# A change to a kernel

A Trainium2 kernel in Tile for eight cores. Each change is traced through the code before it is run; then its result is given, and at the end why.

## The inputs

From the reference program:

~~~python
kernel_name = 'mk_sandwich_d1_jaxref_r8_4c7486'
_drawn_inputs = setup_float32
def setup_float32(seed: int=0):
    np.random.seed(seed)
    _w = jnp.asarray
    def _L0_attn_setup():
        import jax, jax.numpy as jnp
        import numpy as np
        Bsz, L, D, N = (2, 256, 128, 16)
        LN_EPS = 1e-05
        key = jax.random.key(0)
        ks = jax.random.split(key, 5)
        A_log = -jnp.broadcast_to(jnp.log(jnp.arange(1, N + 1, dtype=jnp.float32))[None, :], (D, N))
        return {'x': jax.random.normal(ks[0], (Bsz, L, D), jnp.float32), 'W_dt': jax.random.normal(ks[1], (D, D), jnp.float32) * 0.02, 'b_dt': jnp.zeros((D,), jnp.float32), 'W_B': jax.random.normal(ks[2], (N, D), jnp.float32) * 0.02, 'W_C': jax.random.normal(ks[3], (N, D), jnp.float32) * 0.02, 'D_param': jnp.ones((D,), jnp.float32), 'A_log': A_log, 'gamma': jnp.ones((D,), jnp.float32), 'beta': jnp.zeros((D,), jnp.float32)}
    _L0_attn_in = _L0_attn_setup()
    def _L0_ffn_setup():
        import jax, jax.numpy as jnp
        import numpy as np
        B, S, D, H, E = (2, 256, 128, 512, 8)
        TOP_K = 2
        key = jax.random.key(0)
        ks = jax.random.split(key, 5)
        scale = 0.02
        return {'x': jax.random.normal(ks[0], (B, S, D), dtype=jnp.float32), 'gate_w': jax.random.normal(ks[1], (D, E), dtype=jnp.float32) * scale, 'gate_b': jnp.zeros((E,), dtype=jnp.float32), 'w1': jax.random.normal(ks[2], (E, D, H), dtype=jnp.float32) * scale, 'b1': jnp.zeros((E, H), dtype=jnp.float32), 'w2': jax.random.normal(ks[3], (E, H, D), dtype=jnp.float32) * scale, 'b2': jnp.zeros((E, D), dtype=jnp.float32)}
    _L0_ffn_in = _L0_ffn_setup()
    _d = {'L0_attn_x': _L0_attn_in['x'], 'L0_attn_W_dt': _L0_attn_in['W_dt'], 'L0_attn_b_dt': _L0_attn_in['b_dt'], 'L0_attn_W_B': _L0_attn_in['W_B'], 'L0_attn_W_C': _L0_attn_in['W_C'], 'L0_attn_D_param': _L0_attn_in['D_param'], 'L0_attn_A_log': _L0_attn_in['A_log'], 'L0_attn_gamma': _L0_attn_in['gamma'], 'L0_attn_beta': _L0_attn_in['beta'], 'L0_ffn_gate_w': _L0_ffn_in['gate_w'], 'L0_ffn_gate_b': _L0_ffn_in['gate_b'], 'L0_ffn_w1': _L0_ffn_in['w1'], 'L0_ffn_b1': _L0_ffn_in['b1'], 'L0_ffn_w2': _L0_ffn_in['w2'], 'L0_ffn_b2': _L0_ffn_in['b2']}
    _x0 = _d['L0_attn_x']
    _d['L0_attn_x'] = jax.random.normal(jax.random.fold_in(jax.random.key(0), 1), (8, 512, 128), dtype=_x0.dtype)
    del _x0
    return _d
def setup_float32(seed=0):
    import zlib
    import numpy as np
    out = dict(_drawn_inputs(seed))
    spreads = {'L0_attn_b_dt': (0.0, 0.1),
     'L0_attn_D_param': (1.0, 0.2),
     'L0_attn_gamma': (1.0, 0.2),
     'L0_attn_beta': (0.0, 0.1),
     'L0_ffn_gate_b': (0.0, 0.1),
     'L0_ffn_b1': (0.0, 0.1),
     'L0_ffn_b2': (0.0, 0.1)}
    factors = {}
    for name, (base, spread) in spreads.items():
        noise = np.random.default_rng([zlib.crc32(name.encode()), seed]).standard_normal(out[name].shape)
        drawn = base * np.exp(spread * noise) if base else spread * noise
        out[name] = jnp.asarray(drawn.astype(out[name].dtype))
    for name, factor in factors.items():
        out[name] = (out[name] * factor).astype(out[name].dtype)
    return out
def setup_inputs():
    return {k: jnp.asarray(v).astype(jnp.bfloat16) for k, v in setup_float32(0).items()}
~~~

## The kernel

This version passes the check below.

~~~python
from concourse import mybir
import concourse.bass as bass
from concourse.masks import make_identity
from concourse.kernels.custom_comms.mesh import tile_mesh_allgather_device
A = mybir.AluOpType
F = mybir.ActivationFunctionType
f32 = mybir.dt.float32
bf = mybir.dt.bfloat16
P = 128
NCH = 4
NS = 16
NE = 8
HT = 4
EPS = 1e-5
GROUPS = [list(range(8))]
def input_shard_spec():
    return {"L0_attn_x": (("core_a", "core_b", "hbm"), None, None)}
def kernel(tc, ins, outs):
    nc = tc.nc
    V, S, G, T = nc.vector, nc.scalar, nc.gpsimd, nc.tensor
    x = ins["L0_attn_x"]
    out = outs[0]
    cscr = nc.dram_tensor("c_scratch", [NCH, NS, P], bf)
    with tc.sbuf_pool(name="const", bufs=1) as cp, tc.sbuf_pool(name="work", bufs=2) as wp, \
            tc.psum_pool(name="psA", bufs=2) as pA, tc.psum_pool(name="psB", bufs=1) as pB:
        S.preload_act_table_set("natural_log_exp_and_others")
        xt = cp.tile([P, NCH, P], bf, name="xt")
        nc.sync.dma_start(out=xt[:], in_=x[0].rearrange("(c p) d -> p c d", p=P))
        wdt = cp.tile([P, P], bf, name="wdt")
        nc.scalar.dma_start(out=wdt[:], in_=ins["L0_attn_W_dt"][:, :])
        wbc = cp.tile([2 * NS, P], bf, name="wbc")
        nc.scalar.dma_start(out=wbc[0:NS, :], in_=ins["L0_attn_W_B"][:, :])
        nc.scalar.dma_start(out=wbc[NS:2 * NS, :], in_=ins["L0_attn_W_C"][:, :])
        vecs_b = cp.tile([P, 4], bf, name="vecs_b")
        with nc.allow_non_contiguous_dma(reason="per-partition parameter columns"):
            for i, k in enumerate(("L0_attn_gamma", "L0_attn_beta", "L0_attn_b_dt")):
                nc.sync.dma_start(out=vecs_b[:, i:i + 1], in_=ins[k].rearrange("(d o) -> d o", o=1))
        alog_b = cp.tile([P, NS], bf, name="alog_b")
        nc.sync.dma_start(out=alog_b[:], in_=ins["L0_attn_A_log"][:, :])
        dbc = cp.tile([P, P], bf, name="dbc")
        nc.scalar.dma_start(out=dbc[:], in_=ins["L0_attn_D_param"][:].unsqueeze(0).to_broadcast([P, P]))
        gw_b = cp.tile([P, NE], bf, name="gw_b")
        gr_b = cp.tile([P, NE], bf, name="gr_b")
        nc.sync.dma_start(out=gr_b[:], in_=ins["L0_ffn_gate_w"][0:1, :].to_broadcast([P, NE]))
        nc.sync.dma_start(out=gw_b[0:1, :], in_=ins["L0_ffn_gate_b"][:].unsqueeze(0))
        nc.sync.dma_start(out=gw_b[1:P, :], in_=ins["L0_ffn_gate_w"][1:P, :])
        w1r = cp.tile([P, NE, 512], bf, name="w1r")
        w1b = cp.tile([P, NE, 512], bf, name="w1b")
        w1 = cp.tile([P, NE, 512], bf, name="w1")
        nc.scalar.dma_start(out=w1r[0:1, :, :], in_=ins["L0_ffn_b1"][:, :].unsqueeze(0))
        nc.scalar.dma_start(out=w1r[1:P, :, :], in_=ins["L0_ffn_w1"][:, 1:P, :].rearrange("e d h -> d e h"))
        nc.sync.dma_start(out=w1b[:], in_=ins["L0_ffn_w1"][:, 0, :].unsqueeze(0).to_broadcast([P, NE, 512]))
        w2 = cp.tile([P, NE, HT, P], bf, name="w2")
        nc.sync.dma_start(out=w2[:], in_=ins["L0_ffn_w2"].rearrange("e (p k) d -> p e k d", k=HT))
        b2 = cp.tile([1, NE * P], bf, name="b2")
        nc.scalar.dma_start(out=b2[:], in_=ins["L0_ffn_b2"].rearrange("e d -> (e d)").unsqueeze(0))
        idf = cp.tile([P, P], f32, name="idf")
        make_identity(nc, idf[:])
        idb = cp.tile([P, P], bf, name="idb")
        V.tensor_copy(idb[:], idf[:])
        ones = cp.tile([1, P], bf, name="ones")
        V.memset(ones[:], 1.0)
        epsc = cp.tile([P, 2], f32, name="epsc")
        V.memset(epsc[:, 0:1], EPS)
        V.memset(epsc[:, 1:2], EPS * EPS)
        vecs = cp.tile([P, 4], f32, name="vecs")
        V.tensor_copy(vecs[:, 0:3], vecs_b[:, 0:3])
        gamma, beta, bdt = vecs[:, 0:1], vecs[:, 1:2], vecs[:, 2:3]
        acol = cp.tile([P, NS], f32, name="acol")
        S.activation(acol[:], alog_b[:], F.Exp)
        V.tensor_scalar(acol[:], acol[:], -1.0, None, A.mult)
        gw = cp.tile([P, NE], f32, name="gw")
        V.memset(gr_b[0:1, :], 0.0)
        V.tensor_tensor(gw[:], gw_b[:], gr_b[:], A.subtract)
        V.memset(w1b[0:1, :, :], 0.0)
        wdtT = cp.tile([P, P], bf, name="wdtT")
        pt = pA.tile([P, P], bf, name="pt", tag="misc")
        T.transpose(pt[:], wdt[:], idb[:])
        S.copy(wdtT[:], pt[:])
        wbcT = cp.tile([P, 2 * NS], bf, name="wbcT")
        pt2 = pA.tile([P, 2 * NS], bf, name="pt2", tag="misc")
        T.transpose(pt2[:], wbc[:], idb[0:2 * NS, 0:2 * NS])
        S.copy(wbcT[:], pt2[:])
        st = cp.tile([P, NCH, 6], f32, name="st")
        mv = cp.tile([P, NCH, 2], f32, name="mv")
        for c in range(NCH):
            V.bn_stats(out=st[:, c, :], in_=xt[:, c, :])
            V.bn_aggr(out=mv[:, c, :], in_=st[:, c, :])
        lnv = cp.tile([P, 2, NCH], f32, name="lnv")
        S.activation(lnv[:, 0, :], mv[:, :, 1], F.Ln, bias=epsc[:, 0:1])
        S.activation(lnv[:, 1, :], mv[:, :, 1], F.Ln, bias=epsc[:, 1:2], scale=1.0 + EPS)
        rs = cp.tile([P, 2, NCH], f32, name="rs")
        S.activation(rs[:], lnv[:], F.Exp, scale=-0.5)
        nb = cp.tile([P, 2, NCH], f32, name="nb")
        for i in range(2):
            V.scalar_tensor_tensor(nb[:, i, :], mv[:, :, 0], -1.0, rs[:, i, :], A.mult, A.mult)
        xh = cp.tile([P, NCH, P], bf, name="xh")
        ptx = pA.tile([P, NCH, P], bf, name="ptx", tag="misc")
        for c in range(NCH):
            V.tensor_scalar(xh[:, c, :], xt[:, c, :], rs[:, 1, c:c + 1], nb[:, 1, c:c + 1], A.mult, A.add)
            T.transpose(ptx[:, c, :], xh[:, c, :], idb[:])
        xnT = cp.tile([P, NCH * P], bf, name="xnT")
        S.activation(xnT[:], ptx[:].rearrange("p c t -> p (c t)"), F.Identity, scale=gamma, bias=beta)
        pdt = pA.tile([P, 512], f32, name="pdt", tag="misc")
        T.matmul(pdt[:], lhsT=wdtT[:], rhs=xnT[:], start=True, stop=True)
        pB_ = pA.tile([P, NCH, NS], f32, name="pB_", tag="misc")
        for c in range(NCH):
            T.matmul(pB_[:, c, :], lhsT=xnT[:, c * P:(c + 1) * P], rhs=wbcT[:, 0:NS], start=True, stop=True)
        bsc = cp.tile([P, NCH, NS], f32, name="bsc")
        pC_ = pA.tile([NS, 512], f32, name="pC_", tag="misc")
        T.matmul(pC_[:], lhsT=wbcT[:, NS:2 * NS], rhs=xnT[:], start=True, stop=True)
        spa = cp.tile([P, 512], f32, name="spa")
        S.activation(spa[:], pdt[:], F.Abs, bias=bdt)
        S.activation(spa[:], spa[:], F.Exp, scale=-1.0)
        S.activation(spa[:], spa[:], F.Ln, bias=1.0)
        spr = cp.tile([P, 512], f32, name="spr")
        V.tensor_scalar(spr[:], pdt[:], bdt, 0.0, A.add, A.max)
        dtT = cp.tile([P, 512], f32, name="dtT")
        V.tensor_tensor(dtT[:], spr[:], spa[:], A.add)
        V.tensor_copy(bsc[:], pB_[:])
        csb = cp.tile([NS, 512], bf, name="csb")
        V.tensor_copy(csb[:], pC_[:])
        nc.sync.dma_start(out=cscr[:, :, :].rearrange("c n t -> n c t"), in_=csb[:].rearrange("n (c t) -> n c t", c=NCH))
        uT = cp.tile([P, 512], bf, name="uT")
        V.tensor_tensor(uT[:], dtT[:], xnT[:], A.mult)
        ptu = pA.tile([P, NCH, P], bf, name="ptu", tag="misc")
        for c in range(NCH):
            T.transpose(ptu[:, c, :], uT[:, c * P:(c + 1) * P], idb[:])
        u = cp.tile([P, NCH, P], bf, name="u")
        S.copy(u[:], ptu[:])
        cb = []
        for c in range(NCH):
            t_ = wp.tile([P, NS, P], bf, name=f"cb{c}", tag="cb")
            nc.sync.dma_start(out=t_[:], in_=cscr[c, :, :].unsqueeze(0).to_broadcast([P, NS, P]))
            cb.append(t_)
        yD = cp.tile([P, NCH, P], f32, name="yD")
        for c in range(NCH):
            G.tensor_scalar(yD[:, c, :], xt[:, c, :], rs[:, 0, c:c + 1], nb[:, 0, c:c + 1], A.mult, A.add)
            G.tensor_tensor(yD[:, c, :], yD[:, c, :], dbc[:], A.mult)
        def ln_coefs(src, tag):
            s6 = wp.tile([P, 6], f32, name="s6" + tag, tag="s6" + tag)
            m2 = wp.tile([P, 2], f32, name="m2" + tag, tag="m2" + tag)
            V.bn_stats(out=s6[:], in_=src)
            V.bn_aggr(out=m2[:], in_=s6[:])
            l = wp.tile([P, 3], f32, name="l" + tag, tag="l" + tag)
            S.activation(l[:, 0:1], m2[:, 1:2], F.Ln, bias=epsc[:, 0:1])
            S.activation(l[:, 1:2], l[:, 0:1], F.Exp, scale=-0.5)
            V.scalar_tensor_tensor(l[:, 2:3], m2[:, 0:1], -1.0, l[:, 1:2], A.mult, A.mult)
            return l[:, 1:2], l[:, 2:3]
        hprev = None
        for c in range(NCH):
            adt = wp.tile([P, NS, P], f32, name="adt")
            dg = wp.tile([P, NS, P], bf, name="dg")
            for n in range(NS):
                eng = V if c == 0 else G
                eng.tensor_scalar(adt[:, n, :], dtT[:, c * P:(c + 1) * P], acol[:, n:n + 1], 1.0, A.mult, A.mult)
                G.tensor_scalar(dg[:, n, :], idb[:], bsc[:, c, n:n + 1], 1.0, A.mult, A.mult)
            a = wp.tile([P, NS, P], bf, name="a")
            for g in range(2):
                S.activation(a[:, 8 * g:8 * g + 8, :], adt[:, 8 * g:8 * g + 8, :], F.Exp)
            if c > 0:
                car = wp.tile([P, NS], bf, name="car")
                G.tensor_tensor(car[:], a[:, :, 0], hprev[:, :, P - 1], A.mult)
            G.memset(a[:, :, 0:1], 0.0)
            h = wp.tile([P, NS, P], bf, name="h")
            ch = wp.tile([P, NS, P], bf, name="ch")
            for g in range(4):
                bx = pA.tile([P, 4, P], f32, name="bx")
                T.matmul(bx[:], lhsT=u[:, c, :], rhs=dg[:, 4 * g:4 * g + 4, :], start=True, stop=(c == 0), skip_group_check=True)
                if c > 0:
                    T.matmul(bx[:, :, 0], lhsT=idb[:], rhs=car[:, 4 * g:4 * g + 4], start=False, stop=True, skip_group_check=True)
                V.tensor_tensor_scan(out=h[:, 4 * g:4 * g + 4, :].rearrange("p n t -> p (n t)"),
                                     data0=a[:, 4 * g:4 * g + 4, :].rearrange("p n t -> p (n t)"),
                                     data1=bx[:].rearrange("p n t -> p (n t)"), initial=0.0, op0=A.mult, op1=A.add)
            for g in range(2):
                sl = slice(8 * g, 8 * g + 8)
                V.tensor_tensor(ch[:, sl, :], h[:, sl, :], cb[c][:, sl, :], A.mult)
            hprev = h
            yp = pA.tile([P, P], f32, name="yp", tag="misc")
            for n in range(NS):
                T.matmul(yp[:], lhsT=ch[:, n, :], rhs=idb[:], start=(n == 0), stop=(n == NS - 1))
            y = wp.tile([P, P], f32, name="y")
            V.tensor_tensor(y[:], yp[:], yD[:, c, :], A.add)
            r, b = ln_coefs(y[:], "a")
            yn = wp.tile([P, P], f32, name="yn")
            S.activation(yn[:], y[:], F.Identity, scale=r, bias=b)
            x1 = wp.tile([P, P], f32, name="x1")
            V.tensor_tensor(x1[:], yn[:], xt[:, c, :], A.add)
            r, b = ln_coefs(x1[:], "b")
            xn2 = wp.tile([P, P], f32, name="xn2")
            S.activation(xn2[:], x1[:], F.Identity, scale=r, bias=b)
            V.memset(xn2[:, 0:1], 1.0)
            pxt = pA.tile([P, P], f32, name="pxt", tag="misc")
            T.transpose(pxt[:], xn2[:], idf[:])
            xT = wp.tile([P, P], bf, name="xT")
            S.copy(xT[:], pxt[:])
            xTf = wp.tile([P, P], f32, name="xTf")
            V.tensor_copy(xTf[:], pxt[:])
            pl = pA.tile([P, NE], f32, name="pl", tag="misc")
            T.matmul(pl[:], lhsT=xTf[:], rhs=gw[:], start=True, stop=True)
            lg = wp.tile([P, NE], f32, name="lg")
            V.tensor_copy(lg[:], pl[:])
            mx = wp.tile([P, 8], f32, name="mx")
            V.max(out=mx[:], in_=lg[:])
            nmx = wp.tile([P, 1], f32, name="nmx")
            V.tensor_scalar(nmx[:], mx[:, 0:1], -1.0, None, A.mult)
            ex = wp.tile([P, NE], f32, name="ex")
            sm = wp.tile([P, 2], f32, name="sm")
            S.activation(ex[:], lg[:], F.Exp, bias=nmx[:], accum_out=sm[:, 0:1])
            V.reciprocal(out=sm[:, 1:2], in_=sm[:, 0:1])
            gt = wp.tile([P, NE], f32, name="gt")
            V.tensor_scalar(gt[:], lg[:], mx[:, 1:2], sm[:, 1:2], A.is_ge, A.mult)
            V.tensor_tensor(gt[:], gt[:], ex[:], A.mult)
            eo = pB.tile([P, NE, P], f32, name="eo")
            for k in range(2):
                T.matmul(eo[:, 4 * k:4 * k + 4, :], lhsT=ones[:], rhs=b2[:, 512 * k:512 * k + 512], start=True, stop=False, skip_group_check=True)
            for e in range(NE):
                if c == 0:
                    G.tensor_tensor(w1[:, e, :], w1r[:, e, :], w1b[:, e, :], A.subtract)
                hp = pA.tile([P, HT, P], f32, name="hp")
                for k in range(HT):
                    T.matmul(hp[:, k, :], lhsT=w1[:, e, k::HT], rhs=xT[:], start=True, stop=True)
                hs = wp.tile([P, HT, P], bf, name="hs", bufs=4)
                S.activation(hs[:], hp[:], F.Relu)
                for k in range(HT):
                    T.matmul(eo[:, e, :], lhsT=hs[:, k, :], rhs=w2[:, e, k, :], start=False, stop=(k == HT - 1), skip_group_check=True)
            eg = wp.tile([P, NE, P], bf, name="eg")
            V.tensor_tensor(eg[:], eo[:], gt[:].unsqueeze(2).to_broadcast([P, NE, P]), A.mult)
            z = pA.tile([P, P], f32, name="z", tag="misc")
            for e in range(NE):
                T.matmul(z[:], lhsT=idb[:], rhs=eg[:, e, :], start=(e == 0), stop=(e == NE - 1))
            r, b = ln_coefs(z[:], "c")
            zn = wp.tile([P, P], f32, name="zn")
            S.activation(zn[:], z[:], F.Identity, scale=r, bias=b)
            ob = wp.tile([P, P], bf, name="ob")
            V.tensor_tensor(ob[:], zn[:], x1[:], A.add)
            ev = wp.tile([P, 8, P], bf, name="ev")
            tile_mesh_allgather_device(tc, ev[:], ob[:], "R p f -> S p R f", replica_groups=GROUPS)
            nc.sync.dma_start(out=out[:, c * P:(c + 1) * P, :].rearrange("r p d -> p r d"), in_=ev[:])
~~~

## The check

Each version is built for the chip and then run in the instruction-level simulator with its race detector on. The run must end, and the outputs must be finite and agree with the reference within bounds. A version can fail by a data race, a semaphore race, a deadlock, NaN or inf, wrong values, a read of memory that it has not written, or a refusal by the build. The simulator fills memory that was never written with NaN and refuses most reads of bytes that still belong to an earlier tile. Tile gives a tile its slot at its first write; tiles of one tag take their slots in the order in which the code first writes them, while other ready work may be reordered; a deadlock over slots is found when the kernel is built.

## Change 1, to the kernel above

~~~diff
--- before.py
+++ after.py
@@ -6,234 +6,410 @@
 F = mybir.ActivationFunctionType
 f32 = mybir.dt.float32
 bf = mybir.dt.bfloat16
+hf = mybir.dt.float16
 P = 128
-NCH = 4
+L = 512
 NS = 16
 NE = 8
 HT = 4
 EPS = 1e-5
 GROUPS = [list(range(8))]
+CHUNKS = [(0, 128), (128, 256), (384, 128)]
+PE_B = 8
 def input_shard_spec():
     return {"L0_attn_x": (("core_a", "core_b", "hbm"), None, None)}
+def adv(gen, k=1):
+    for _ in range(k):
+        if next(gen, gen) is gen:
+            return
+def run(gen):
+    for _ in gen:
+        pass
+def chain(*gens):
+    for g in gens:
+        yield from g
 def kernel(tc, ins, outs):
+    with tc.sbuf_pool(name="const", bufs=1) as cp, tc.sbuf_pool(name="work", bufs=2) as wp, \
+            tc.psum_pool(name="ps", bufs=1) as pp, tc.manual_schedule():
+        body(tc, ins, outs, cp, wp, pp)
+def body(tc, ins, outs, cp, wp, pp):
     nc = tc.nc
     V, S, G, T = nc.vector, nc.scalar, nc.gpsimd, nc.tensor
     x = ins["L0_attn_x"]
     out = outs[0]
-    cscr = nc.dram_tensor("c_scratch", [NCH, NS, P], bf)
-    with tc.sbuf_pool(name="const", bufs=1) as cp, tc.sbuf_pool(name="work", bufs=2) as wp, \
-            tc.psum_pool(name="psA", bufs=2) as pA, tc.psum_pool(name="psB", bufs=1) as pB:
-        S.preload_act_table_set("natural_log_exp_and_others")
-        xt = cp.tile([P, NCH, P], bf, name="xt")
-        nc.sync.dma_start(out=xt[:], in_=x[0].rearrange("(c p) d -> p c d", p=P))
-        wdt = cp.tile([P, P], bf, name="wdt")
-        nc.scalar.dma_start(out=wdt[:], in_=ins["L0_attn_W_dt"][:, :])
-        wbc = cp.tile([2 * NS, P], bf, name="wbc")
-        nc.scalar.dma_start(out=wbc[0:NS, :], in_=ins["L0_attn_W_B"][:, :])
-        nc.scalar.dma_start(out=wbc[NS:2 * NS, :], in_=ins["L0_attn_W_C"][:, :])
-        vecs_b = cp.tile([P, 4], bf, name="vecs_b")
-        with nc.allow_non_contiguous_dma(reason="per-partition parameter columns"):
-            for i, k in enumerate(("L0_attn_gamma", "L0_attn_beta", "L0_attn_b_dt")):
-                nc.sync.dma_start(out=vecs_b[:, i:i + 1], in_=ins[k].rearrange("(d o) -> d o", o=1))
-        alog_b = cp.tile([P, NS], bf, name="alog_b")
-        nc.sync.dma_start(out=alog_b[:], in_=ins["L0_attn_A_log"][:, :])
-        dbc = cp.tile([P, P], bf, name="dbc")
-        nc.scalar.dma_start(out=dbc[:], in_=ins["L0_attn_D_param"][:].unsqueeze(0).to_broadcast([P, P]))
-        gw_b = cp.tile([P, NE], bf, name="gw_b")
-        gr_b = cp.tile([P, NE], bf, name="gr_b")
-        nc.sync.dma_start(out=gr_b[:], in_=ins["L0_ffn_gate_w"][0:1, :].to_broadcast([P, NE]))
-        nc.sync.dma_start(out=gw_b[0:1, :], in_=ins["L0_ffn_gate_b"][:].unsqueeze(0))
-        nc.sync.dma_start(out=gw_b[1:P, :], in_=ins["L0_ffn_gate_w"][1:P, :])
-        w1r = cp.tile([P, NE, 512], bf, name="w1r")
-        w1b = cp.tile([P, NE, 512], bf, name="w1b")
-        w1 = cp.tile([P, NE, 512], bf, name="w1")
-        nc.scalar.dma_start(out=w1r[0:1, :, :], in_=ins["L0_ffn_b1"][:, :].unsqueeze(0))
-        nc.scalar.dma_start(out=w1r[1:P, :, :], in_=ins["L0_ffn_w1"][:, 1:P, :].rearrange("e d h -> d e h"))
-        nc.sync.dma_start(out=w1b[:], in_=ins["L0_ffn_w1"][:, 0, :].unsqueeze(0).to_broadcast([P, NE, 512]))
-        w2 = cp.tile([P, NE, HT, P], bf, name="w2")
-        nc.sync.dma_start(out=w2[:], in_=ins["L0_ffn_w2"].rearrange("e (p k) d -> p e k d", k=HT))
-        b2 = cp.tile([1, NE * P], bf, name="b2")
-        nc.scalar.dma_start(out=b2[:], in_=ins["L0_ffn_b2"].rearrange("e d -> (e d)").unsqueeze(0))
-        idf = cp.tile([P, P], f32, name="idf")
-        make_identity(nc, idf[:])
-        idb = cp.tile([P, P], bf, name="idb")
-        V.tensor_copy(idb[:], idf[:])
-        ones = cp.tile([1, P], bf, name="ones")
-        V.memset(ones[:], 1.0)
-        epsc = cp.tile([P, 2], f32, name="epsc")
-        V.memset(epsc[:, 0:1], EPS)
-        V.memset(epsc[:, 1:2], EPS * EPS)
-        vecs = cp.tile([P, 4], f32, name="vecs")
-        V.tensor_copy(vecs[:, 0:3], vecs_b[:, 0:3])
-        gamma, beta, bdt = vecs[:, 0:1], vecs[:, 1:2], vecs[:, 2:3]
-        acol = cp.tile([P, NS], f32, name="acol")
-        S.activation(acol[:], alog_b[:], F.Exp)
-        V.tensor_scalar(acol[:], acol[:], -1.0, None, A.mult)
-        gw = cp.tile([P, NE], f32, name="gw")
-        V.memset(gr_b[0:1, :], 0.0)
-        V.tensor_tensor(gw[:], gw_b[:], gr_b[:], A.subtract)
-        V.memset(w1b[0:1, :, :], 0.0)
-        wdtT = cp.tile([P, P], bf, name="wdtT")
-        pt = pA.tile([P, P], bf, name="pt", tag="misc")
-        T.transpose(pt[:], wdt[:], idb[:])
-        S.copy(wdtT[:], pt[:])
-        wbcT = cp.tile([P, 2 * NS], bf, name="wbcT")
-        pt2 = pA.tile([P, 2 * NS], bf, name="pt2", tag="misc")
-        T.transpose(pt2[:], wbc[:], idb[0:2 * NS, 0:2 * NS])
-        S.copy(wbcT[:], pt2[:])
-        st = cp.tile([P, NCH, 6], f32, name="st")
-        mv = cp.tile([P, NCH, 2], f32, name="mv")
-        for c in range(NCH):
-            V.bn_stats(out=st[:, c, :], in_=xt[:, c, :])
-            V.bn_aggr(out=mv[:, c, :], in_=st[:, c, :])
-        lnv = cp.tile([P, 2, NCH], f32, name="lnv")
-        S.activation(lnv[:, 0, :], mv[:, :, 1], F.Ln, bias=epsc[:, 0:1])
-        S.activation(lnv[:, 1, :], mv[:, :, 1], F.Ln, bias=epsc[:, 1:2], scale=1.0 + EPS)
-        rs = cp.tile([P, 2, NCH], f32, name="rs")
-        S.activation(rs[:], lnv[:], F.Exp, scale=-0.5)
-        nb = cp.tile([P, 2, NCH], f32, name="nb")
-        for i in range(2):
-            V.scalar_tensor_tensor(nb[:, i, :], mv[:, :, 0], -1.0, rs[:, i, :], A.mult, A.mult)
-        xh = cp.tile([P, NCH, P], bf, name="xh")
-        ptx = pA.tile([P, NCH, P], bf, name="ptx", tag="misc")
-        for c in range(NCH):
-            V.tensor_scalar(xh[:, c, :], xt[:, c, :], rs[:, 1, c:c + 1], nb[:, 1, c:c + 1], A.mult, A.add)
-            T.transpose(ptx[:, c, :], xh[:, c, :], idb[:])
-        xnT = cp.tile([P, NCH * P], bf, name="xnT")
-        S.activation(xnT[:], ptx[:].rearrange("p c t -> p (c t)"), F.Identity, scale=gamma, bias=beta)
-        pdt = pA.tile([P, 512], f32, name="pdt", tag="misc")
-        T.matmul(pdt[:], lhsT=wdtT[:], rhs=xnT[:], start=True, stop=True)
-        pB_ = pA.tile([P, NCH, NS], f32, name="pB_", tag="misc")
-        for c in range(NCH):
-            T.matmul(pB_[:, c, :], lhsT=xnT[:, c * P:(c + 1) * P], rhs=wbcT[:, 0:NS], start=True, stop=True)
-        bsc = cp.tile([P, NCH, NS], f32, name="bsc")
-        pC_ = pA.tile([NS, 512], f32, name="pC_", tag="misc")
-        T.matmul(pC_[:], lhsT=wbcT[:, NS:2 * NS], rhs=xnT[:], start=True, stop=True)
-        spa = cp.tile([P, 512], f32, name="spa")
-        S.activation(spa[:], pdt[:], F.Abs, bias=bdt)
+    NC = len(CHUNKS)
+    scr = [nc.dram_tensor(f"bc_scratch{c}", [2 * NS, tl], hf) for c, (_, tl) in enumerate(CHUNKS)]
+    xt = []
+    for c, (t0, tl) in enumerate(CHUNKS):
+        xt.append(cp.tile([P, tl // P, P], bf, name=f"xt{c}"))
+    def load_x(c):
+        t0, tl = CHUNKS[c]
+        nc.sync.dma_start(out=xt[c][:], in_=x[0, t0:t0 + tl, :].rearrange("(p j) d -> p j d", p=P))
+    S.preload_act_table_set("natural_log_exp_and_others")
+    alog_b = cp.tile([P, NS], bf, name="alog_b")
+    wdt = cp.tile([P, P], bf, name="wdt")
+    stk = cp.tile([2 * NS + 2, P], bf, name="stk")
+    bdt = cp.tile([1, P], bf, name="bdt")
+    load_x(0)
+    nc.sync.dma_start(out=stk[0:NS, :], in_=ins["L0_attn_W_B"][:, :])
+    nc.sync.dma_start(out=stk[NS:2 * NS, :], in_=ins["L0_attn_W_C"][:, :])
+    nc.sync.dma_start(out=wdt[:], in_=ins["L0_attn_W_dt"][:, :])
+    nc.sync.dma_start(out=alog_b[:], in_=ins["L0_attn_A_log"][:, :])
+    nc.gpsimd.dma_start(out=stk[2 * NS:2 * NS + 1, :], in_=ins["L0_attn_gamma"][:].unsqueeze(0))
+    nc.gpsimd.dma_start(out=stk[2 * NS + 1:2 * NS + 2, :], in_=ins["L0_attn_beta"][:].unsqueeze(0))
+    for c in range(1, NC):
+        load_x(c)
+    w1 = cp.tile([P, NE, 512], bf, name="w1")
+    w2 = cp.tile([P, NE, HT, P], bf, name="w2")
+    w1v = ins["L0_ffn_w1"].rearrange("e d h -> d e h")
+    nc.sync.dma_start(out=w1[:, 0:4, :], in_=w1v[:, 0:4, :])
+    idf = cp.tile([P, P], f32, name="idf")
+    make_identity(nc, idf[:])
+    idb = cp.tile([P, P], bf, name="idb")
+    idh = cp.tile([P, P], hf, name="idh")
+    ones = cp.tile([1, 256], bf, name="ones")
+    onesf = cp.tile([1, P], f32, name="onesf")
+    epsc = cp.tile([P, 2], f32, name="epsc")
+    V.memset(epsc[:, 0:1], EPS)
+    V.memset(epsc[:, 1:2], EPS * EPS)
+    V.memset(ones[:], 1.0)
+    V.memset(onesf[:], 1.0)
+    V.tensor_copy(idb[:], idf[:])
+    V.tensor_copy(idh[:], idf[:])
+    nc.gpsimd.dma_start(out=bdt[:], in_=ins["L0_attn_b_dt"][:].unsqueeze(0))
+    dbc = cp.tile([P, P], bf, name="dbc")
+    gw_b = cp.tile([P, NE], bf, name="gw_b")
+    gb_b = cp.tile([1, NE], bf, name="gb_b")
+    b1 = cp.tile([NE, 512], bf, name="b1")
+    b2 = cp.tile([1, NE * P], bf, name="b2")
+    nc.gpsimd.dma_start(out=dbc[:], in_=ins["L0_attn_D_param"][:].unsqueeze(0).to_broadcast([P, P]))
+    nc.gpsimd.dma_start(out=gw_b[:], in_=ins["L0_ffn_gate_w"][:, :])
+    nc.gpsimd.dma_start(out=gb_b[:], in_=ins["L0_ffn_gate_b"][:].unsqueeze(0))
+    def rstd_of(var, shape, tag, bias=0, scale=1.0):
+        l = wp.tile(shape, f32, name="ln" + tag, tag="ln" + tag)
+        S.activation(l[:], var, F.Ln, bias=epsc[:, bias:bias + 1], scale=scale)
+        r = wp.tile(shape, f32, name="rs" + tag, tag="rs" + tag)
+        S.activation(r[:], l[:], F.Exp, scale=-0.5)
+        return r
+    st8 = [dict() for _ in CHUNKS]
+    JT = L // P
+    mv_all = cp.tile([P, JT, 2], f32, name="mv_all")
+    r1_all = cp.tile([P, 2, JT], f32, name="r1_all")
+    r0_all = cp.tile([P, 2, JT], f32, name="r0_all")
+    l_all = cp.tile([P, 2, JT], f32, name="l_all")
+    st_all = cp.tile([P, JT, 6], f32, name="st_all")
+    for c, (t0, tl) in enumerate(CHUNKS):
+        js = slice(t0 // P, (t0 + tl) // P)
+        st8[c].update(J=tl // P, js=js, mv=mv_all[:, js, :], r1=r1_all[:, :, js], r0=r0_all[:, :, js], st=st_all[:, js, :])
+    def stats(c):
+        s = st8[c]
+        for j in range(s["J"]):
+            V.bn_stats(out=s["st"][:, j, :], in_=xt[c][:, j, :])
+        for j in range(s["J"]):
+            V.bn_aggr(out=s["mv"][:, j, :], in_=s["st"][:, j, :])
+    def rstd1(js):
+        S.activation(l_all[:, 0, js], mv_all[:, js, 1], F.Ln, bias=epsc[:, 1:2], scale=1.0 + EPS)
+        S.activation(r1_all[:, 0, js], l_all[:, 0, js], F.Exp, scale=-0.5)
+        V.scalar_tensor_tensor(r1_all[:, 1, js], mv_all[:, js, 0], -1.0, r1_all[:, 0, js], A.mult, A.mult)
+    def rstd0(js):
+        S.activation(l_all[:, 1, js], mv_all[:, js, 1], F.Ln, bias=epsc[:, 0:1])
+        S.activation(r0_all[:, 0, js], l_all[:, 1, js], F.Exp, scale=-0.5)
+        G.tensor_tensor(r0_all[:, 1, js], mv_all[:, js, 0], r0_all[:, 0, js], A.mult)
+    def norm(c):
+        s = st8[c]
+        J, mv, r1 = s["J"], s["mv"], s["r1"]
+        xh = cp.tile([P, J, P], hf, name=f"xh{c}")
+        ptx = pp.tile([P, J, P], hf, name="ptx", tag="hp", bufs=2)
+        for j in range(J):
+            V.tensor_scalar(xh[:, j, :], xt[c][:, j, :], r1[:, 0, j:j + 1], r1[:, 1, j:j + 1], A.mult, A.add)
+            T.transpose(ptx[:, j, :], xh[:, j, :], idh[:])
+        xnT = cp.tile([P, J * P], hf, name=f"xnT{c}")
+        S.activation(xnT[:].rearrange("d (p j) -> d j p", j=J), ptx[:], F.Identity, scale=gb[:, 0:1], bias=gb[:, 1:2])
+        s.update(xnT=xnT)
+    def proj(c):
+        s = st8[c]
+        tl, xnT = CHUNKS[c][1], s["xnT"]
+        pd = pp.tile([P, 2, 256], f32, name="pd", tag="hp", bufs=2)
+        pdt, pbc = pd[:, 0, 0:tl], pd[0:2 * NS, 1, 0:tl]
+        T.matmul(pdt, lhsT=wdtT[:], rhs=xnT[:], start=True, stop=False)
+        T.matmul(pdt, lhsT=bdt[:], rhs=ones[:, 0:tl], start=False, stop=True)
+        T.matmul(pbc, lhsT=wbcT[:], rhs=xnT[:], start=True, stop=True)
+        spa = wp.tile([P, tl], f32, name="spa")
+        S.activation(spa[:], pdt, F.Abs)
+        bcs = cp.tile([2 * NS, tl], hf, name=f"bcs{c}")
+        V.tensor_copy(bcs[:], pbc)
+        nc.sync.dma_start(out=scr[c][:, :], in_=bcs[:])
         S.activation(spa[:], spa[:], F.Exp, scale=-1.0)
         S.activation(spa[:], spa[:], F.Ln, bias=1.0)
-        spr = cp.tile([P, 512], f32, name="spr")
-        V.tensor_scalar(spr[:], pdt[:], bdt, 0.0, A.add, A.max)
-        dtT = cp.tile([P, 512], f32, name="dtT")
-        V.tensor_tensor(dtT[:], spr[:], spa[:], A.add)
-        V.tensor_copy(bsc[:], pB_[:])
-        csb = cp.tile([NS, 512], bf, name="csb")
-        V.tensor_copy(csb[:], pC_[:])
-        nc.sync.dma_start(out=cscr[:, :, :].rearrange("c n t -> n c t"), in_=csb[:].rearrange("n (c t) -> n c t", c=NCH))
-        uT = cp.tile([P, 512], bf, name="uT")
-        V.tensor_tensor(uT[:], dtT[:], xnT[:], A.mult)
-        ptu = pA.tile([P, NCH, P], bf, name="ptu", tag="misc")
-        for c in range(NCH):
-            T.transpose(ptu[:, c, :], uT[:, c * P:(c + 1) * P], idb[:])
-        u = cp.tile([P, NCH, P], bf, name="u")
-        S.copy(u[:], ptu[:])
-        cb = []
-        for c in range(NCH):
-            t_ = wp.tile([P, NS, P], bf, name=f"cb{c}", tag="cb")
-            nc.sync.dma_start(out=t_[:], in_=cscr[c, :, :].unsqueeze(0).to_broadcast([P, NS, P]))
-            cb.append(t_)
-        yD = cp.tile([P, NCH, P], f32, name="yD")
-        for c in range(NCH):
-            G.tensor_scalar(yD[:, c, :], xt[:, c, :], rs[:, 0, c:c + 1], nb[:, 0, c:c + 1], A.mult, A.add)
-            G.tensor_tensor(yD[:, c, :], yD[:, c, :], dbc[:], A.mult)
-        def ln_coefs(src, tag):
-            s6 = wp.tile([P, 6], f32, name="s6" + tag, tag="s6" + tag)
-            m2 = wp.tile([P, 2], f32, name="m2" + tag, tag="m2" + tag)
-            V.bn_stats(out=s6[:], in_=src)
-            V.bn_aggr(out=m2[:], in_=s6[:])
-            l = wp.tile([P, 3], f32, name="l" + tag, tag="l" + tag)
-            S.activation(l[:, 0:1], m2[:, 1:2], F.Ln, bias=epsc[:, 0:1])
-            S.activation(l[:, 1:2], l[:, 0:1], F.Exp, scale=-0.5)
-            V.scalar_tensor_tensor(l[:, 2:3], m2[:, 0:1], -1.0, l[:, 1:2], A.mult, A.mult)
-            return l[:, 1:2], l[:, 2:3]
-        hprev = None
-        for c in range(NCH):
-            adt = wp.tile([P, NS, P], f32, name="adt")
-            dg = wp.tile([P, NS, P], bf, name="dg")
-            for n in range(NS):
-                eng = V if c == 0 else G
-                eng.tensor_scalar(adt[:, n, :], dtT[:, c * P:(c + 1) * P], acol[:, n:n + 1], 1.0, A.mult, A.mult)
-                G.tensor_scalar(dg[:, n, :], idb[:], bsc[:, c, n:n + 1], 1.0, A.mult, A.mult)
-            a = wp.tile([P, NS, P], bf, name="a")
-            for g in range(2):
-                S.activation(a[:, 8 * g:8 * g + 8, :], adt[:, 8 * g:8 * g + 8, :], F.Exp)
+        yield
+        dt = cp.tile([P, tl], hf, name=f"dt{c}")
+        V.scalar_tensor_tensor(dt[:], pdt, 0.0, spa[:], A.max, A.add)
+        u = cp.tile([P, tl], hf, name=f"u{c}")
+        V.tensor_tensor(u[:], dt[:], xnT[:], A.mult)
+        npe = PE_B if c == 0 else 0
+        bb = wp.tile([P, NS, tl], hf, name="bb")
+        cb = wp.tile([P, NS, tl], hf, name="cb")
+        a = wp.tile([P, NS, tl], hf, name="a")
+        bx = wp.tile([P, NS, tl], hf, name="bx")
+        s.update(dt=dt, u=u, npe=npe, bb=bb, cb=cb, a=a, bx=bx, nper=512 // tl)
+        yield
+    def bcast(c):
+        s = st8[c]
+        tl, npe = CHUNKS[c][1], s["npe"]
+        nc.sync.dma_start(out=s["bb"][:, npe:, :], in_=scr[c][npe:NS, :].unsqueeze(0).to_broadcast([P, NS - npe, tl]))
+        nc.sync.dma_start(out=s["cb"][:], in_=scr[c][NS:2 * NS, :].unsqueeze(0).to_broadcast([P, NS, tl]))
+    def decay(c, g):
+        s = st8[c]
+        tl, nper = CHUNKS[c][1], s["nper"]
+        pa = pp.tile([P, nper, tl], f32, name="pa", tag="pa", bufs=2)
+        for i in range(nper):
+            T.matmul(pa[:, i, :], lhsT=dA[:, nper * g + i, :], rhs=s["dt"][:], start=True, stop=True)
+        S.activation(s["a"][:, nper * g:nper * (g + 1), :], pa[:], F.Exp)
+    def binput(c, g):
+        s = st8[c]
+        tl, nper = CHUNKS[c][1], s["nper"]
+        n = nper * g
+        sl = slice(n, n + nper)
+        ub = s["u"][:].unsqueeze(1).to_broadcast([P, nper, tl])
+        if n < s["npe"]:
+            V.tensor_tensor(s["bx"][:, sl, :], s["pb"][g][:], ub, A.mult)
+        else:
+            G.tensor_tensor(s["bx"][:, sl, :], s["bb"][:, sl, :], ub, A.mult)
+    def bpe(c):
+        s = st8[c]
+        tl, nper = CHUNKS[c][1], 512 // CHUNKS[c][1]
+        s["pb"] = []
+        for g in range(PE_B // nper):
+            pb = pp.tile([P, nper, tl], f32, name="pb", tag="eo", bufs=2)
+            for i in range(nper):
+                n = nper * g + i
+                T.matmul(pb[:, i, :], lhsT=wbcT[:, n:n + 1].to_broadcast([P, P]), rhs=s["xnT"][:], start=True, stop=True)
+            s["pb"].append(pb)
+    def ydirect(c):
+        s = st8[c]
+        J, mv, r0 = s["J"], s["mv"], s["r0"]
+        yD = cp.tile([P, J, P], f32, name=f"yD{c}")
+        for j in range(J):
+            G.tensor_scalar(yD[:, j, :], xt[c][:, j, :], r0[:, 0, j:j + 1], r0[:, 1, j:j + 1], A.mult, A.subtract)
+        G.tensor_tensor(yD[:], yD[:], dbc[:].unsqueeze(1).to_broadcast([P, J, P]), A.mult)
+        s.update(yD=yD)
+    def inputs(c):
+        for g in range(NS * CHUNKS[c][1] // 512):
+            decay(c, g)
+            binput(c, g)
+            yield
+    def cmul(c, g):
+        s = st8[c]
+        J, nper = s["J"], s["nper"]
+        sl = slice(g * nper, (g + 1) * nper)
+        if g == 0:
+            s["yp"] = pp.tile([P, J, P], f32, name="yp", tag="yp")
+            for j in range(J):
+                T.matmul(s["yp"][:, j, :], lhsT=idf[:], rhs=s["yD"][:, j, :], start=(j == 0), stop=False, skip_group_check=True)
+        V.tensor_tensor(s["ch"][:, sl, :], s["h"][:, sl, :], s["cb"][:, sl, :], A.mult)
+        for j in range(J):
+            for n in range(g * nper, (g + 1) * nper):
+                T.matmul(s["yp"][:, j, :], lhsT=s["ch"][:, n, j::J], rhs=idh[:], start=False, stop=(n == NS - 1), skip_group_check=True)
+    def scan(c):
+        s = st8[c]
+        tl = CHUNKS[c][1]
+        J, nper = s["J"], s["nper"]
+        h = wp.tile([P, NS, tl], hf, name="h")
+        ch = wp.tile([P, NS, tl], hf, name="ch")
+        s.update(h=h, ch=ch)
+        pend = []
+        for n in range(NS):
+            init = 0.0 if c == 0 else st8[c - 1]["h"][:, n, CHUNKS[c - 1][1] - 1:CHUNKS[c - 1][1]]
+            V.tensor_tensor_scan(out=h[:, n, :], data0=s["a"][:, n, :], data1=s["bx"][:, n, :], initial=init, op0=A.mult, op1=A.add)
+            if pend and n % nper == 0:
+                cmul(c, pend.pop(0))
+            if n % nper == nper - 1:
+                pend.append(n // nper)
+            yield
+        for g in pend:
+            cmul(c, g)
+        yield
+    def post(c):
+        s = st8[c]
+        t0, tl = CHUNKS[c]
+        J = s["J"]
+        yp = s["yp"]
+        mvs = cp.tile([P, 3, J, 2], f32, name=f"mvs{c}")
+        s6 = cp.tile([P, 3, J, 6], f32, name=f"s6{c}")
+        x1 = wp.tile([P, J, P], f32, name="x1")
+        for j in range(J):
+            V.bn_stats(out=s6[:, 0, j, :], in_=yp[:, j, :])
+        for j in range(J):
+            V.bn_aggr(out=mvs[:, 0, j, :], in_=s6[:, 0, j, :])
+        ra = rstd_of(mvs[:, 0, :, 1], [P, J], "a")
+        yield
+        for j in range(J):
+            V.scalar_tensor_tensor(x1[:, j, :], yp[:, j, :], ra[:, j:j + 1], xt[c][:, j, :], A.mult, A.add)
+        na = wp.tile([P, J], f32, name="na")
+        for j in range(J):
+            V.bn_stats(out=s6[:, 1, j, :], in_=x1[:, j, :])
+        for j in range(J):
+            V.bn_aggr(out=mvs[:, 1, j, :], in_=s6[:, 1, j, :])
+        rb = rstd_of(mvs[:, 1, :, 1], [P, J], "b")
+        V.scalar_tensor_tensor(na[:], mvs[:, 0, :, 0], -1.0, ra[:], A.mult, A.mult)
+        yield
+        nbb = wp.tile([P, J], f32, name="nbb")
+        V.scalar_tensor_tensor(nbb[:], mvs[:, 1, :, 0], -1.0, rb[:], A.mult, A.mult)
+        xn2 = wp.tile([P, J, P], f32, name="xn2")
+        xT = wp.tile([P, J, P], hf, name="xT")
+        xTf = wp.tile([P, J, P], f32, name="xTf")
+        pm = pp.tile([P, 512], f32, name="pm", tag="misc")
+        pxt = pm[:, 0:J * P].rearrange("p (j t) -> p j t", j=J)
+        pl = pm[:, 256:256 + J * NE].rearrange("p (j e) -> p j e", j=J)
+        for j in range(J):
+            S.activation(xn2[:, j, :], x1[:, j, :], F.Identity, scale=rb[:, j:j + 1], bias=nbb[:, j:j + 1])
+            T.transpose(pxt[:, j, :], xn2[:, j, :], idf[:])
+        S.copy(xT[:], pxt)
+        V.tensor_copy(xTf[:], pxt)
+        yield
+        mx = wp.tile([P, J, 8], f32, name="mx")
+        nmx = wp.tile([P, J], f32, name="nmx")
+        ex = wp.tile([P, J, NE], f32, name="ex")
+        sm = wp.tile([P, 2, J], f32, name="sm")
+        gt = wp.tile([P, J, NE], f32, name="gt")
+        def router():
+            for j in range(J):
+                T.matmul(pl[:, j, :], lhsT=xTf[:, j, :], rhs=gw[:], start=True, stop=False, skip_group_check=True)
+                T.matmul(pl[:, j, :], lhsT=onesf[:], rhs=gbf[:], start=False, stop=True, skip_group_check=True)
+            for j in range(J):
+                V.max(out=mx[:, j, :], in_=pl[:, j, :])
+            V.tensor_scalar(nmx[:], mx[:, :, 0], -1.0, None, A.mult)
+            for j in range(J):
+                S.activation(ex[:, j, :], pl[:, j, :], F.Exp, bias=nmx[:, j:j + 1], accum_out=sm[:, 0, j:j + 1])
+            yield
+            V.reciprocal(out=sm[:, 1, :], in_=sm[:, 0, :])
+            for j in range(J):
+                V.scalar_tensor_tensor(gt[:, j, :], pl[:, j, :], mx[:, j, 1:2], ex[:, j, :], A.is_ge, A.mult)
+            for j in range(J):
+                V.tensor_scalar(gt[:, j, :], gt[:, j, :], sm[:, 1, j:j + 1], None, A.mult)
+            yield
+        kper = 512 // tl
+        xTv = xT[:].rearrange("p j t -> p (j t)")
+        def hidden(e):
+            hs = wp.tile([P, HT, tl], hf, name="hs", bufs=3)
+            for k0 in range(0, HT, kper):
+                hp = pp.tile([P, kper, tl], f32, name="hp", bufs=2)
+                for k in range(kper):
+                    T.matmul(hp[:, k, :], lhsT=w1[:, e, k0 + k::HT], rhs=xTv, start=True, stop=False)
+                    T.matmul(hp[:, k, :], lhsT=b1[:, k0 + k::HT], rhs=idb[0:NE, e:e + 1].to_broadcast([NE, tl]), start=False, stop=True)
+                S.activation(hs[:, k0:k0 + kper, :], hp[:], F.Relu)
+            return hs
+        eos = {}
+        egs = [wp.tile([P, NE, P], hf, name=f"eg{j}", tag=f"eg{j}") for j in range(J)]
+        def second(e, hs):
+            half = e // 4
+            for j in range(J):
+                if e % 4 == 0:
+                    eos[half, j] = pp.tile([P, 4, P], f32, name="eo", bufs=2)
+                    T.matmul(eos[half, j][:], lhsT=ones[:, 0:P], rhs=b2[:, 512 * half:512 * half + 512], start=True, stop=False, skip_group_check=True)
+                for k in range(HT):
+                    T.matmul(eos[half, j][:, e % 4, :], lhsT=hs[:, k, j * P:(j + 1) * P], rhs=w2[:, e, k, :], start=False, stop=(k == HT - 1), skip_group_check=True)
+            if e % 4 == 3:
+                hsl = slice(4 * half, 4 * half + 4)
+                for j in range(J):
+                    V.tensor_tensor(egs[j][:, hsl, :], eos[half, j][:], gt[:, j, hsl].unsqueeze(2).to_broadcast([P, 4, P]), A.mult)
+        rt = router()
+        prev = None
+        for e in range(NE):
+            hs = hidden(e)
+            if e < 2:
+                adv(rt)
+            if prev is not None:
+                second(e - 1, prev)
+            prev = hs
+            yield
+        second(NE - 1, prev)
+        yield
+        ob = wp.tile([P, J, P], bf, name="ob")
+        z = pp.tile([P, J, P], f32, name="z", tag="misc")
+        for j in range(J):
+            for e in range(NE):
+                T.matmul(z[:, j, :], lhsT=idh[:], rhs=egs[j][:, e, :], start=(e == 0), stop=(e == NE - 1), skip_group_check=True)
+            V.bn_stats(out=s6[:, 2, j, :], in_=z[:, j, :])
+        for j in range(J):
+            V.bn_aggr(out=mvs[:, 2, j, :], in_=s6[:, 2, j, :])
+        rc = rstd_of(mvs[:, 2, :, 1], [P, J], "c")
+        yield
+        nbc = wp.tile([P, J], f32, name="nbc")
+        V.scalar_tensor_tensor(nbc[:], mvs[:, 2, :, 0], -1.0, rc[:], A.mult, A.mult)
+        V.tensor_tensor(nbc[:], nbc[:], na[:], A.add)
+        zn = wp.tile([P, J, P], f32, name="zn")
+        for j in range(J):
+            S.activation(zn[:, j, :], z[:, j, :], F.Identity, scale=rc[:, j:j + 1], bias=nbc[:, j:j + 1])
+        V.tensor_tensor(ob[:], zn[:], x1[:], A.add)
+        yield
+        ev = cp.tile([P, 8, J * P], bf, name=f"ev{c}")
+        tile_mesh_allgather_device(tc, ev[:], ob[:].rearrange("p j d -> p (j d)"), "R p f -> S p R f", replica_groups=GROUPS)
+        nc.sync.dma_start(out=out[:, t0:t0 + tl, :].rearrange("r (p j) d -> p r (j d)", j=J), in_=ev[:])
+        yield
+    acol = cp.tile([P, NS], f32, name="acol")
+    acoln = cp.tile([P, NS], hf, name="acoln")
+    dA = cp.tile([P, NS, P], hf, name="dA")
+    gb = cp.tile([P, 2], f32, name="gb")
+    wdtT = cp.tile([P, P], hf, name="wdtT")
+    wbcT = cp.tile([P, 2 * NS], hf, name="wbcT")
+    j0 = st8[0]["js"]
+    jr = slice(j0.stop, JT)
+    stats(0)
+    rstd1(j0)
+    pt2 = pp.tile([P, 2 * NS + 2], bf, name="pt2", tag="misc")
+    pt = pp.tile([P, P], bf, name="pt", tag="yp")
+    T.transpose(pt2[:], stk[:], idb[0:2 * NS + 2, 0:2 * NS + 2])
+    T.transpose(pt[:], wdt[:], idb[:])
+    V.tensor_copy(gb[:], pt2[:, 2 * NS:2 * NS + 2])
+    S.copy(wbcT[:], pt2[:, 0:2 * NS])
+    S.copy(wdtT[:], pt[:])
+    norm(0)
+    S.activation(acol[:], alog_b[:], F.Exp)
+    p0 = proj(0)
+    adv(p0)
+    bpe(0)
+    V.tensor_scalar(acoln[:], acol[:], -1.0, None, A.mult)
+    for g in range(4):
+        sl = slice(4 * g, 4 * g + 4)
+        (V if g < 2 else G).tensor_tensor(dA[:, sl, :], idh[:].unsqueeze(1).to_broadcast([P, 4, P]),
+                                          acoln[:, sl].unsqueeze(2).to_broadcast([P, 4, P]), A.mult)
+    for c in range(1, NC):
+        stats(c)
+    rstd1(jr)
+    adv(p0)
+    bcast(0)
+    for c in range(1, NC):
+        norm(c)
+    gw = cp.tile([P, NE], f32, name="gw")
+    gbf = cp.tile([1, NE], f32, name="gbf")
+    G.tensor_copy(gw[:], gw_b[:])
+    G.tensor_copy(gbf[:], gb_b[:])
+    nc.gpsimd.dma_start(out=b1[:], in_=ins["L0_ffn_b1"][:, :])
+    nc.gpsimd.dma_start(out=b2[:], in_=ins["L0_ffn_b2"].rearrange("e d -> (e d)").unsqueeze(0))
+    nc.sync.dma_start(out=w1[:, 4:8, :], in_=w1v[:, 4:8, :])
+    in0 = inputs(0)
+    adv(in0)
+    rstd0(slice(0, JT))
+    ydirect(0)
+    run(in0)
+    w2v = ins["L0_ffn_w2"].rearrange("e (p k) d -> p e k d", k=HT)
+    def nextp(c):
+        yield from proj(c)
+        bcast(c)
+        yield
+        if c == 1:
+            nc.sync.dma_start(out=w2[:], in_=w2v)
+        ydirect(c)
+        yield from inputs(c)
+    posts = iter(())
+    for c in range(NC):
+        nx = nextp(c + 1) if c + 1 < NC else iter(())
+        for _ in scan(c):
+            adv(nx)
             if c > 0:
-                car = wp.tile([P, NS], bf, name="car")
-                G.tensor_tensor(car[:], a[:, :, 0], hprev[:, :, P - 1], A.mult)
-            G.memset(a[:, :, 0:1], 0.0)
-            h = wp.tile([P, NS, P], bf, name="h")
-            ch = wp.tile([P, NS, P], bf, name="ch")
-            for g in range(4):
-                bx = pA.tile([P, 4, P], f32, name="bx")
-                T.matmul(bx[:], lhsT=u[:, c, :], rhs=dg[:, 4 * g:4 * g + 4, :], start=True, stop=(c == 0), skip_group_check=True)
-                if c > 0:
-                    T.matmul(bx[:, :, 0], lhsT=idb[:], rhs=car[:, 4 * g:4 * g + 4], start=False, stop=True, skip_group_check=True)
-                V.tensor_tensor_scan(out=h[:, 4 * g:4 * g + 4, :].rearrange("p n t -> p (n t)"),
-                                     data0=a[:, 4 * g:4 * g + 4, :].rearrange("p n t -> p (n t)"),
-                                     data1=bx[:].rearrange("p n t -> p (n t)"), initial=0.0, op0=A.mult, op1=A.add)
-            for g in range(2):
-                sl = slice(8 * g, 8 * g + 8)
-                V.tensor_tensor(ch[:, sl, :], h[:, sl, :], cb[c][:, sl, :], A.mult)
-            hprev = h
-            yp = pA.tile([P, P], f32, name="yp", tag="misc")
-            for n in range(NS):
-                T.matmul(yp[:], lhsT=ch[:, n, :], rhs=idb[:], start=(n == 0), stop=(n == NS - 1))
-            y = wp.tile([P, P], f32, name="y")
-            V.tensor_tensor(y[:], yp[:], yD[:, c, :], A.add)
-            r, b = ln_coefs(y[:], "a")
-            yn = wp.tile([P, P], f32, name="yn")
-            S.activation(yn[:], y[:], F.Identity, scale=r, bias=b)
-            x1 = wp.tile([P, P], f32, name="x1")
-            V.tensor_tensor(x1[:], yn[:], xt[:, c, :], A.add)
-            r, b = ln_coefs(x1[:], "b")
-            xn2 = wp.tile([P, P], f32, name="xn2")
-            S.activation(xn2[:], x1[:], F.Identity, scale=r, bias=b)
-            V.memset(xn2[:, 0:1], 1.0)
-            pxt = pA.tile([P, P], f32, name="pxt", tag="misc")
-            T.transpose(pxt[:], xn2[:], idf[:])
-            xT = wp.tile([P, P], bf, name="xT")
-            S.copy(xT[:], pxt[:])
-            xTf = wp.tile([P, P], f32, name="xTf")
-            V.tensor_copy(xTf[:], pxt[:])
-            pl = pA.tile([P, NE], f32, name="pl", tag="misc")
-            T.matmul(pl[:], lhsT=xTf[:], rhs=gw[:], start=True, stop=True)
-            lg = wp.tile([P, NE], f32, name="lg")
-            V.tensor_copy(lg[:], pl[:])
-            mx = wp.tile([P, 8], f32, name="mx")
-            V.max(out=mx[:], in_=lg[:])
-            nmx = wp.tile([P, 1], f32, name="nmx")
-            V.tensor_scalar(nmx[:], mx[:, 0:1], -1.0, None, A.mult)
-            ex = wp.tile([P, NE], f32, name="ex")
-            sm = wp.tile([P, 2], f32, name="sm")
-            S.activation(ex[:], lg[:], F.Exp, bias=nmx[:], accum_out=sm[:, 0:1])
-            V.reciprocal(out=sm[:, 1:2], in_=sm[:, 0:1])
-            gt = wp.tile([P, NE], f32, name="gt")
-            V.tensor_scalar(gt[:], lg[:], mx[:, 1:2], sm[:, 1:2], A.is_ge, A.mult)
-            V.tensor_tensor(gt[:], gt[:], ex[:], A.mult)
-            eo = pB.tile([P, NE, P], f32, name="eo")
-            for k in range(2):
-                T.matmul(eo[:, 4 * k:4 * k + 4, :], lhsT=ones[:], rhs=b2[:, 512 * k:512 * k + 512], start=True, stop=False, skip_group_check=True)
-            for e in range(NE):
-                if c == 0:
-                    G.tensor_tensor(w1[:, e, :], w1r[:, e, :], w1b[:, e, :], A.subtract)
-                hp = pA.tile([P, HT, P], f32, name="hp")
-                for k in range(HT):
-                    T.matmul(hp[:, k, :], lhsT=w1[:, e, k::HT], rhs=xT[:], start=True, stop=True)
-                hs = wp.tile([P, HT, P], bf, name="hs", bufs=4)
-                S.activation(hs[:], hp[:], F.Relu)
-                for k in range(HT):
-                    T.matmul(eo[:, e, :], lhsT=hs[:, k, :], rhs=w2[:, e, k, :], start=False, stop=(k == HT - 1), skip_group_check=True)
-            eg = wp.tile([P, NE, P], bf, name="eg")
-            V.tensor_tensor(eg[:], eo[:], gt[:].unsqueeze(2).to_broadcast([P, NE, P]), A.mult)
-            z = pA.tile([P, P], f32, name="z", tag="misc")
-            for e in range(NE):
-                T.matmul(z[:], lhsT=idb[:], rhs=eg[:, e, :], start=(e == 0), stop=(e == NE - 1))
-            r, b = ln_coefs(z[:], "c")
-            zn = wp.tile([P, P], f32, name="zn")
-            S.activation(zn[:], z[:], F.Identity, scale=r, bias=b)
-            ob = wp.tile([P, P], bf, name="ob")
-            V.tensor_tensor(ob[:], zn[:], x1[:], A.add)
-            ev = wp.tile([P, 8, P], bf, name="ev")
-            tile_mesh_allgather_device(tc, ev[:], ob[:], "R p f -> S p R f", replica_groups=GROUPS)
-            nc.sync.dma_start(out=out[:, c * P:(c + 1) * P, :].rearrange("r p d -> p r d"), in_=ev[:])
+                adv(posts)
+        run(nx)
+        run(posts)
+        posts = post(c)
+    run(posts)
~~~

### Trace

**1. Hunk inventory, in order.**
- Header: `NCH` goes; `CHUNKS = [(0,128),(128,256),(384,128)]`, `PE_B = 8` and the generator helpers arrive.
- `kernel`: one PSUM pool with `bufs=1`, plus `tc.manual_schedule()`.
- Loads: token layout `(p j)`; `stk` holds B, C, gamma, beta; `w1` is loaded directly; new `b1`, `gb_b`, `idh`, `onesf`.
- Stats, norm and proj: shared `mv_all`/`r1_all`/`r0_all`; tag `hp` for `ptx` and `pd`; DRAM `scr[c]`.
- `decay`, `binput`, `bpe`: tags `pa` and `eo`; diagonal `dA` in fp16.
- `scan`/`cmul`: one scan per state, tag `yp`.
- `post`: tags `misc`, `hp`, `eo`; folded mean; per-chunk `ev`.
- Tail: the interleaving of `scan`, `nextp` and `post`.

**2. PSUM space.** Tags are `hp` 2, `pa` 2, `eo` 2, `yp` 1 and `misc` 1, so 8 slots. Largest tiles: `pd` 2·256·4 = 2048 B, `pa` 512·4 = 2048, `eo` 4·128·4 = 2048, `pm` 2048, `yp` at most 2·128·4 = 1024. Each is one bank, and 8 banks exist. SBUF: the six wide work tags take 8 KiB × 2 each, 96 KiB; other work tiles take about 30 KiB and constants about 45 KiB. About 171 KiB is far below roughly 208.

**3. Token layout.** Chunk 1 has J=2, token `t = 2p+j`. `xnT[:].rearrange("d (p j) -> d j p", j=J)` restores sequence order along the free axis. `s["ch"][:, n, j::J]` then takes tokens j, j+2, ..., giving rows p, which matches `xt`, `yD` and the output view `"r (p j) d -> p r (j d)"`.

**4. Does the prologue read anything early?** `gb` is copied from `pt2` before `norm(0)` reads it. `wbcT` and `wdtT` precede `proj(0)`. The first `adv(p0)` stops after the Ln; `bpe(0)` needs `s["xnT"]`, set by `norm`, and `wbcT`. The second `adv(p0)` makes `dt`, `u`, `bb` and `cb`; `bcast(0)` follows. `dA` precedes `decay(0, 0)`. `bb` rows 0..7 are unwritten in chunk 0, but groups 0 and 1 (n = 0, 4) take `if n < s["npe"]` and read `pb`; groups 2 and 3 read rows 8..15, which the DMA wrote. Chunks 1 and 2 have npe = 0 and a full `bb`.

**5. Can slots deadlock in the prologue?** `hp` goes ptx0, pd0, ptx1, ptx2. ptx1 follows ptx0's Identity activation. ptx2 takes pd0's slot, whose last reader, `V.scalar_tensor_tensor(dt[:], pdt, ...)`, is in the second `adv(p0)`, before `norm(1)`. `eo` holds pb0 and pb1; both are consumed by `run(in0)`, long before the first `eo` tile of `second`.

**6. The one-slot `yp`.** Question: can `cmul(1, 0)` want the bank while `post(0)` still has reads to issue? In scan(1), nper = 2. After n=0, `adv(posts)` issues the `bn_stats` of yp0. After n=1, it issues the `x1` operations, the last reads of yp0. At n=2, `if pend and n % nper == 0` calls `cmul(1,0)`, the first write of yp1. In scan(2), nper = 4, so the write comes at n=4, later still. The margin is exact for chunk 1, and it holds.

**7. Other rotating tags.** `h` for chunk 2 takes h0's slot; h0's last reader is the `init` of scan(1), n=15. `bb2`, `a2` and `bx2` are written by `nextp(2)` during scan(1), after all chunk 0 readers were issued. `cb2` likewise follows the last `cmul(0, g)`. `pm` is read until the gate is done at e=1, and `z` follows e=7. Posts never overlap, since `run(posts)` precedes `posts = post(c)`. With J=2 both `eo` slots are used by half 0, and their readers `egs[j]` are issued at e=3's `second`, before half 1 allocates. `hs` has 3 slots and at most 2 live.

**8. Written bits.** The Trainium skill's PSUM page says a flagged first matmul clears bits across the bank and quadrants, not data, and that an unflagged one overwrites where bits are clear. In `yp`, `start=(j == 0)` clears once; j=1's `yD` matmul finds clear bits and overwrites; later ones add. In `hp`, `pl`, `pd` and `z`, each group finishes before the next start. `eo` starts across all 512 columns with b2, then only adds. `z[:, 0]` is read by `bn_stats` while j=1 is matmulled into its bank; Tile orders same-bank pairs of different engines.

**9. Arithmetic.** Softplus is `max(x,0) + ln(1+exp(-|x|))`, with bias added by the ones matmul. `x1` omits the constant `-mean*ra`; the following normalization removes it, and `nbc + na` restores it in the residual. `yD` is `x*r0 - mean*r0`, subtracted properly, times `dbc`. `b1` against column e of `idb` selects b1[e]; `k::HT` matches w2's `(p k)`. The old row-0 subtraction went together with the `xn2[:, 0:1] = 1` trick, so both being absent is consistent. The gate adds its bias via `onesf`/`gbf`, and tests `pl >= mx[1]`.

**10. Range in fp16.** The smallest decay is near exp(-dt), since `acol` is exp(-log n) = 1/n; nothing overflows. The state is rounded to fp16 only on output and at two chunk carries, finer than the bf16 used before.

**11. Operand rules.** `scalar_tensor_tensor` on `pdt`/`spa`, `pl`/`ex` and `yp`/`xt` each has one PSUM tensor. GpSimd touches only SBUF. The fp16 `init` is a [P,1] scalar, which the Trainium skill's VectorE page allows at its own dtype. 2-byte transposes write PSUM tiles of equal dtype with unit step and even length. `w1` (bf16) against `xTv` (fp16), and `hs` against `w2`, mix two 2-byte formats; the Trainium skill does not say whether a builder check minds, and no printed line refuses it. fp32 pairs with fp32 throughout.

**12. DRAM, DMA and collective.** `scr[c]` is written from `bcs`, then read by `bcast`, a tracked dependency on one named tensor per chunk. No DMA casts: fp16 to fp16, bf16 to bf16. `w2` is loaded in `nextp(1)`, before post(0) is even created. `w1[:, 4:8]` is issued before the scans. `ev{c}` has its own constant bytes, so no late remote write can meet a reused slot. The gather's body is not printed.

**13. Weighing.** No fault survives. The riskiest access is the reuse of the only `yp` bank by `cmul(1,0)`, closed by `post(0)`'s second step issuing the `x1` reads before scan(1) reaches n=2. Residual doubt lies in the mixed 2-byte matmuls and in the gather under manual scheduling. The forecast is that the version passes.

Verdict before the run: it passes the check (chance of passing: 80 in 100).

### Result

The version passed the check.

## Why change 1 passed

A near version deadlocked:

~~~text
concourse.bass_interp.DeadlockException: Deadlock detected!
Tile yp_409 (needed by I-410, InstMatmult from kernel.py::211) is waiting for a slot of tag 'yp' (without tag= or offset=, a tile's tag is its name) of pool 'ps' (bufs=1); all of that tag's slots are held by yp_302.
If the tiles on a line above must be live at the same time, raise bufs= for their tag or give some of them another tag.
Core 0, ins I-411, InstMatmult from kernel.py::211 deadlocked waiting for instruction I-410, InstMatmult from kernel.py::211 to start in instruction I-411
[cut]
~~~

From that version to this one (the hunks that bear on the fault; 7 others are left out):

~~~diff
--- before.py
+++ after.py
@@ -196,4 +203,8 @@
         J, nper = s["J"], s["nper"]
         sl = slice(g * nper, (g + 1) * nper)
+        if g == 0:
+            s["yp"] = pp.tile([P, J, P], f32, name="yp", tag="yp")
+            for j in range(J):
+                T.matmul(s["yp"][:, j, :], lhsT=idf[:], rhs=s["yD"][:, j, :], start=(j == 0), stop=False, skip_group_check=True)
         V.tensor_tensor(s["ch"][:, sl, :], s["h"][:, sl, :], s["cb"][:, sl, :], A.mult)
         for j in range(J):
@@ -206,8 +217,5 @@
         h = wp.tile([P, NS, tl], hf, name="h")
         ch = wp.tile([P, NS, tl], hf, name="ch")
-        yp = pp.tile([P, J, P], f32, name="yp", tag="yp")
-        s.update(h=h, ch=ch, yp=yp)
-        for j in range(J):
-            T.matmul(yp[:, j, :], lhsT=idf[:], rhs=s["yD"][:, j, :], start=True, stop=False, skip_group_check=True)
+        s.update(h=h, ch=ch)
         pend = []
         for n in range(NS):
~~~

The tightest place is tag `yp`, one slot under `bufs=1`. The next chunk's first write is the `idf` matmul in `cmul(c, 0)`, under `if g == 0`. In chunk 1, `nper` is 2, so that matmul is issued at n=2. By then `adv(posts)` has run twice, and the second segment of `post(0)` contains the `x1` operations, the last reads of the old `yp`. In chunk 2, `nper` is 4, so the write comes at n=4.

The near version allocated `yp` and issued its matmuls at the top of `scan`, before any `adv(posts)`. The message names `yp_409` waiting for the slot held by `yp_302`, likely chunks 1 and 0.

The code gives a likely cycle. The blocked matmul stands on TensorE ahead of the `proj(2)` matmuls that the first `adv(nx)` issues. `V.tensor_copy(bcs[:], pbc)` needs those matmuls, and on VectorE it stands ahead of the `bn_stats` reads of the old `yp`. The message supplies the slot rule; `tc.manual_schedule()` makes TensorE and VectorE issue their instructions in the order written.

`start=(j == 0)` also replaces `start=True`. With two groups in one bank, the second flagged matmul would have cleared the first group's bits and lost its `yD` term (not run).

On a chip. No chip run of this version is shown, and a pass in the simulator leaves that open.

The trace in hindsight. Step 6 decided it: the `x1` reads are issued before `cmul(1, 0)` writes the only `yp` bank. It checked this margin without tracing the cycle through `proj(2)` and VectorE that a too-early write would close. Step 8 covered the written bits in `yp`. The pass settles, for the check only, the doubts of steps 11 and 13: the matmuls mixing bf16 with fp16 are accepted with values in bounds, and the gather works under `manual_schedule`. The gather rested on a body that is not printed.

To carry over. When generators interleave the producer and consumer of a single-slot PSUM tile under a manual schedule, check that the old tile's last read is issued before the new tile's first write, and follow what is queued behind that write on the in-order engines.
